# A change to a kernel

A Trainium2 kernel in raw Bass. Each change is traced through the code before it is run; then its result is given, and at the end why.

## The inputs

From the reference program:

~~~python
kernel_name = 'mk_adj_resnorm_d1_adj_r2_4f5836'
_drawn_inputs = setup_inputs
def setup_inputs(seed: int=0):
    np.random.seed(seed)
    _w = jnp.asarray
    def _rec_inputs():
        import jax
        import jax.numpy as jnp
        _gk = jax.random.key(seed)
        x = -0.0005207 + 1.001 * jax.random.normal(jax.random.fold_in(_gk, 1), (4096, 128), jnp.float32)
        _a = jax.random.bernoulli(jax.random.fold_in(_gk, 2), 0.000976562, (4096, 4096))
        _a = jnp.logical_or(_a, jnp.swapaxes(_a, -1, -2))
        _a = jnp.logical_or(_a, jnp.eye(4096, dtype=bool))
        adj = _a.astype(jnp.int32)
        return (x, adj)
    x, adj = _rec_inputs()
    def _L0_gnn_setup():
        import math
        import jax, jax.numpy as jnp
        import numpy as np
        N = 4096
        F_IN = 128
        F_OUT = 128
        key = jax.random.key(seed)
        ks = jax.random.split(key, 9)
        s = 1.0 / math.sqrt(F_IN)
        return {'x': jax.random.normal(ks[0], (N, F_IN), dtype=jnp.float32), 'adj': jax.random.randint(ks[1], (N, N), 0, 2, dtype=jnp.int32), 'Wq': jax.random.uniform(ks[2], (F_OUT, F_IN), jnp.float32, -s, s), 'bq': jax.random.uniform(ks[3], (F_OUT,), jnp.float32, -s, s), 'Wk': jax.random.uniform(ks[4], (F_OUT, F_IN), jnp.float32, -s, s), 'bk': jax.random.uniform(ks[5], (F_OUT,), jnp.float32, -s, s), 'Wv': jax.random.uniform(ks[6], (F_OUT, F_IN), jnp.float32, -s, s), 'bv': jax.random.uniform(ks[7], (F_OUT,), jnp.float32, -s, s)}
    _L0_gnn_all = _L0_gnn_setup()
    _L0_gnn_in = {k: v for k, v in _L0_gnn_all.items() if k in ('Wq', 'bq', 'Wk', 'bk', 'Wv', 'bv')}
    del _L0_gnn_all
    return {'x': x, 'adj': adj, 'L0_gnn_Wq': _L0_gnn_in['Wq'], 'L0_gnn_bq': _L0_gnn_in['bq'], 'L0_gnn_Wk': _L0_gnn_in['Wk'], 'L0_gnn_bk': _L0_gnn_in['bk'], 'L0_gnn_Wv': _L0_gnn_in['Wv'], 'L0_gnn_bv': _L0_gnn_in['bv']}
def setup_inputs(seed=0):
    import zlib
    import numpy as np
    out = dict(_drawn_inputs(seed))
    spreads = {}
    factors = {'L0_gnn_bq': 8.0, 'L0_gnn_bk': 8.0}
    for name, (base, spread) in spreads.items():
        noise = np.random.default_rng([zlib.crc32(name.encode()), seed]).standard_normal(out[name].shape)
        drawn = base * np.exp(spread * noise) if base else spread * noise
        out[name] = jnp.asarray(drawn.astype(out[name].dtype))
    for name, factor in factors.items():
        out[name] = (out[name] * factor).astype(out[name].dtype)
    return out
~~~

## The kernel

This version passes the check below. Parts that the changes do not touch are left out, as marked.

~~~python
import math
from contextlib import ExitStack
import concourse.bass as bass
from concourse import mybir
ALU = mybir.AluOpType
ACT = mybir.ActivationFunctionType
AX_X = mybir.AxisListType.X
F32 = mybir.dt.float32
F16 = mybir.dt.float16
I32 = mybir.dt.int32
P = 128
STEPS = 8
BANK = 512
PIECE = 2 * BANK
MASKED = -9000000000000000.0
EPS = 1e-5
LOG_P_SCALE = 15.0 * math.log(2.0)
DMA_COLS = (PIECE, PIECE)
BY_DMA = len(DMA_COLS)
FIRST_PE = sum(DMA_COLS) // BANK
PE_GROUPS = STEPS - FIRST_PE
T_AT = {4: 6, 5: 7, 6: 8, 7: 10}
PV_ORDER = (4, 5, 6, 0, 1, 7, 2, 3)
Q_AT = (4, 6, 8, 10, 11, 12, 13)
V_AT = range(2, 2 + STEPS)
POOL_OPS = 11
LOW_PARTS = 4
LAST_OPS = 9
WARM_UP = 12
X_CHUNKS = ((0, 1), (1, 2), (2, 3), (3, 4), (4, 6), (6, 8))
HAS_ATT, HAS_Y, HAS_MEAN = 2, 5, 6
def attention_kernel(nc, x, adj, wq, bq, wk, bk, wv, bv, out):
    N, D = x.shape
    TILES = N // P
    PIECES = N // PIECE
    BLOCKS = BANK // P
    SCALE = float(D) ** -0.5
    VW = 2 * D
    assert D == P and N == STEPS * BANK and TILES % 2 == 0
    with ExitStack() as ctx:
        def sb(name, shape, dt):
            return ctx.enter_context(nc.sbuf_tensor(name, shape, dt))
        def psum(name, shape):
            return ctx.enter_context(nc.psum_tensor(name, shape, F32))
        def sem(name):
            return ctx.enter_context(nc.semaphore(name))
        ps_scores = [psum(f"ps_scores{n}", [P, PIECE]) for n in range(2)]
        ps_t = [psum(f"ps_t{n}", [P, BANK]) for n in range(2)]
        ps_out = [psum(f"ps_out{n}", [P, BANK]) for n in range(2)]
        x_rows = sb("x_rows", [P, TILES, D], F32)
        x_t = sb("x_t", [P, N], F32)
        w_rows = sb("w_rows", [P, 3, D], F32)
        w_t = sb("w_t", [P, 3, D], F32)
        b_cols = sb("b_cols", [P, 2], F32)
        bv_rows = sb("bv_rows", [P, D], F32)
        ident = sb("ident", [P, P], F32)
        q_hi = sb("q_hi", [P, N], F16)
        q_lo = sb("q_lo", [P, N], F16)
        k_hi = sb("k_hi", [P, N], F16)
        k_lo = sb("k_lo", [P, N], F16)
# ... lines 61 to 66 left out
        neg_max = sb("neg_max", [P, 2], F32)
        p_hi = sb("p_hi", [P, PE_GROUPS, BANK], F16)
        p_lo = sb("p_lo", [P, PE_GROUPS, BANK], F16)
        p_rows = [sb(f"p_rows{c}", [P, 2 * DMA_COLS[c]], F16) for c in range(BY_DMA)]
        p_turned = [[sb(f"p_turned{c}_{n}", [P, 2 * DMA_COLS[c] // P, P], F16) for n in range(2)] for c in range(BY_DMA)]
        max_raw = sb("max_raw", [P, 2], F32)
        p_sums = sb("p_sums", [P, 2, PIECES], F32)
        p_sum = sb("p_sum", [P, 2], F32)
        recip = sb("recip", [P, 2], F32)
        att2 = sb("att2", [P, 2, 2 * D], F32)
# ... lines 77 to 97 left out
        wv_in = sem("wv_in")
        b_in = sem("b_in")
        bv_in = sem("bv_in")
        x_in = [sem(f"x_in{n}") for n in range(len(X_CHUNKS))]
        consts_set = sem("consts_set")
        ident_set = sem("ident_set")
        wt_ready = sem("wt_ready")
        wt_copied = sem("wt_copied")
        wvt_ready = sem("wvt_ready")
        wvt_copied = sem("wvt_copied")
        xt_ready = sem("xt_ready")
        xt_copied = sem("xt_copied")
        proj_ready = sem("proj_ready")
        proj_hi = sem("proj_hi")
        proj_lo = sem("proj_lo")
        v_ready = sem("v_ready")
# ... lines 114 to 117 left out
        scores_ready = sem("scores_ready")
        masked_ready = sem("masked_ready")
        max_found = sem("max_found")
        max_ready = sem("max_ready")
        exp_done = sem("exp_done")
        pt_ready = sem("pt_ready")
        phi_ready = sem("phi_ready")
# ... lines 125 to 149 left out
        x_tiled = x.rearrange("(t p) d -> p t d", p=P)
        adj_tiled = adj.rearrange("(t p) m -> t p m", p=P)
        out_tiled = out.rearrange("(t p) d -> t p d", p=P)
        def ps_xt(g):
            return ps_scores[g // 2 % 2][:, g % 2 * BANK:(g % 2 + 1) * BANK]
        ps_proj = ps_t + ps_out
        proj = [("q", 0, 3)] + [("k", g, g % 4) for g in range(STEPS)]
        AHEAD = len(proj)
        proj += [("q", g, g % 2) for g in range(1, STEPS)]
        def q_at(t):
            return [AHEAD + Q_AT.index(t)] if t in Q_AT else []
        def v_at(t):
            return [V_AT.index(t)] if t in V_AT else []
        def user_before(n):
            return max([m + 1 for m in range(n) if proj[m][2] == proj[n][2]], default=0)
        def last_user(bank):
            return 1 + max(n for n, p in enumerate(proj) if p[2] == bank)
        def ps_v(g):
            return ps_out[g % 2]
        def pv_count(i, g):
            return STEPS * i + PV_ORDER.index(g) + 1
        def exp_count(i, c):
            return PIECES * i + c + 1
        def bank_of(s, g):
            return (PE_GROUPS * s + g - FIRST_PE) % 2
        LAST = TILES - 1
        LAST_PE = DMA_COLS[0] // BANK
# ... lines 177 to 189 left out
        def _(sp):
            for n, (begin, end) in enumerate(X_CHUNKS):
                tiles = slice(begin * BLOCKS, end * BLOCKS)
                sp.dma_start(x_rows[:, tiles, :], x_tiled[:, tiles, :]).then_inc(x_in[n], 16)
                if n == 2:
                    sp.dma_start(b_cols[:, 0:1], bq.rearrange("(p a) -> p a", a=1)).then_inc(b_in, 16)
                    sp.dma_start(b_cols[:, 1:2], bk.rearrange("(p a) -> p a", a=1)).then_inc(b_in, 16)
            sp.dma_start(bv_rows[:, :], bv.rearrange("(a d) -> a d", a=1).to_broadcast([P, D])).then_inc(bv_in, 16)
            def load_half(i, slot, h, first):
                if not first:
                    sp.wait_ge(masked_ready, PIECES * (i - 2) + 2 * h + 2)
                cols = slice(2 * h * PIECE, 2 * (h + 1) * PIECE)
                sp.dma_start(adj_sb[slot][:, cols], adj_tiled[i, :, cols]).then_inc(adj_in[slot][h], 16)
            def load(i, slot):
                for h in range(2):
                    load_half(i, slot, h, True)
            def store(i, slot):
                sp.wait_ge(pool_done, POOL_OPS * (i + 1))
                sp.dma_start(out_tiled[i], y_out[:, slot, :]).then_inc(stored[slot], 16)
            def turn(i, s, c):
                sp.wait_ge(rows_lo, BY_DMA * i + c + 1)
                sp.sem_inc(turn_begun, 1)
                sp.dma_start_transpose(p_turned[c][s][:, :, :], p_rows[c][:, :]).then_inc(turned[c], 16)
            def period(p, n, head=True, turns_0=True, turns_1=True, stores=True, loads=True):
                if turns_1:
                    turn(p - 2, n, 1)
                if head:
                    load_half(p + 1, 1 - n, 1, False)
                if stores:
                    store(p - 4, n)
                if turns_0:
                    turn(p - 1, 1 - n, 0)
                if loads:
                    load_half(p + 2, n, 0, False)
            load(0, 0)
            load(1, 1)
            period(0, 0, head=False, turns_0=False, turns_1=False, stores=False)
            period(1, 1, turns_1=False, stores=False)
            period(2, 0, stores=False)
            period(3, 1, stores=False)
            with sp.Fori(2, TILES // 2 - 1) as pair:
                for n in range(2):
                    period(2 * pair + n, n)
            period(TILES - 2, 0, loads=False)
            period(TILES - 1, 1, head=False, loads=False)
            turn(LAST - 1, 0, 1)
            store(LAST - 3, 0)
            turn(LAST, 1, 0)
            for i, slot in ((LAST - 2, 1), (LAST - 1, 0)):
                sp.wait_ge(late_done[slot], POOL_OPS)
                sp.dma_start(out_tiled[i], y_out[:, slot, :]).then_inc(stored[slot], 16)
            sp.wait_ge(last_done, LAST_OPS)
            sp.dma_start(out_tiled[TILES - 1], y_out[:, 1, :]).then_inc(stored[1], 16)
            for n in range(2):
                sp.wait_ge(stored[n], 16 * (TILES // 2))
        @block.gpsimd
        def _(pool):
            nc.gpsimd.memset(ident[:, :], 0.0).then_inc(consts_set, 1)
            for n, value in enumerate((-1.0 / D, 1.0 / D, EPS, -0.5, -1.0)):
                nc.gpsimd.memset(stat_consts[:, n:n + 1], value).then_inc(consts_set, 1)
            pool.wait_ge(consts_set, 6)
            nc.gpsimd.affine_select(out=ident[:, :], in_=ident[:, :], compare_op=ALU.not_equal, fill=1.0,
                                    base=0, pattern=[[-1, P]], channel_multiplier=1).then_inc(ident_set, 1)
            for g in range(STEPS):
                rows = slice(g * BLOCKS, (g + 1) * BLOCKS)
                pool.wait_ge(v_copied, 2 * g + 2)
                nc.gpsimd.tensor_tensor(v_parts[:, rows, 0:D], v_sb[:, g % 2], v_parts[:, rows, D:2 * D],
                                        ALU.subtract).then_inc(v_lo, 1)
            def low_rows(i, s, c):
                pool.wait_ge(rows_hi, BY_DMA * i + c + 1)
                w = DMA_COLS[c]
                for b in range(LOW_PARTS):
# ... lines 262 to 298 left out
            def period(p, n, has_rows=True, has_end=True, first=False):
                base = POOL_OPS * (p - 3)
                if has_end:
                    finish_att(p - 3, 1 - n, pool_done, base)
                if has_rows:
                    low_rows(p - 1, 1 - n, 0)
                if has_end:
                    finish_y(p - 3, 1 - n, pool_done, base)
                    finish_mean(p - 3, 1 - n, pool_done, base)
                if has_rows:
                    low_rows(p - 1, 1 - n, 1)
                if has_end:
                    finish_norm(p - 3, 1 - n, pool_done, base, first)
            period(1, 1, has_end=False)
            period(2, 0, has_end=False)
            pool.wait_ge(bv_in, 16)
            period(3, 1, first=True)
            period(4, 0, first=True)
            period(5, 1)
            with pool.Fori(3, TILES // 2) as pair:
                for n in range(2):
# ... lines 320 to 328 left out
            finish_norm(LAST - 1, 0, late_done[0], 0, False)
            pool.wait_ge(last_done, 8)
            nc.gpsimd.tensor_tensor(rstd[:, 1:2], var_eps[:, 1:2], stat_consts[:, 3:4], ALU.pow).then_inc(last_rstd, 1)
        @block.scalar
        def _(act):
            act.dma_start(w_rows[:, 0, :], wq).then_inc(w_in, 16)
            act.dma_start(w_rows[:, 1, :], wk).then_inc(w_in, 16)
            act.dma_start(w_rows[:, 2, :], wv).then_inc(wv_in, 16)
            def copy_x(g):
                act.wait_ge(xt_ready, g + 1)
                nc.scalar.activation(x_t[:, g * BANK:(g + 1) * BANK], ps_xt(g), ACT.Copy).then_inc(xt_copied, 1)
            def high_of_projection(n):
                which, g, bank = proj[n]
                cols = slice(g * BANK, (g + 1) * BANK)
                act.wait_ge(proj_ready, n + 1)
                if which == "k":
                    ins = nc.scalar.activation(k_hi[:, cols], ps_proj[bank][:, :], ACT.Identity, bias=b_cols[:, 1:2])
                else:
                    ins = nc.scalar.activation(q_hi[:, cols], ps_proj[bank][:, :], ACT.Identity, bias=b_cols[:, 0:1])
                ins.then_inc(proj_hi, 1)
            def copy_v(g):
                act.wait_ge(v_ready, g + 1)
                if g >= 2:
                    act.wait_ge(v_lo, g - 1)
                v = ps_v(g)[:, :].rearrange("p (b d) -> p b d", d=D)
                nc.scalar.activation(v_sb[:, g % 2], v, ACT.Copy).then_inc(v_copied, 1)
                nc.scalar.activation(v_parts[:, g * BLOCKS:(g + 1) * BLOCKS, D:2 * D], v, ACT.Copy).then_inc(v_copied, 1)
            copy_x(0)
            act.wait_ge(wt_ready, 1)
            nc.scalar.activation(w_t[:, 0:2, :], ps_t[0][:, 0:2 * D].rearrange("p (n d) -> p n d", d=D), ACT.Copy).then_inc(wt_copied, 1)
            copy_x(1)
            act.wait_ge(b_in, 16 * 2)
            high_of_projection(0)
            for g in range(2, STEPS + 2):
                if g < STEPS:
                    copy_x(g)
                if g == 2:
                    act.wait_ge(wvt_ready, 1)
                    nc.scalar.activation(w_t[:, 2, :], ps_out[0][:, 0:D], ACT.Copy).then_inc(wvt_copied, 1)
                high_of_projection(g - 1)
            def exp_piece(i, s, c, first):
                if c == 0:
                    act.wait_ge(max_ready, i + 1)
                    if not first:
                        act.wait_ge(recip_ready, i - 1)
                cols = slice(c * PIECE, (c + 1) * PIECE)
                nc.scalar.activation(s_sb[s][:, cols], s_sb[s][:, cols], ACT.Exp,
                                     bias=neg_max[:, s:s + 1], accum_out=p_sums[:, s, c:c + 1]).then_inc(exp_done, 1)
            def high_part(i, s, g, first):
                k = g - FIRST_PE
# ... lines 379 to 405 left out
            def last_high_part(g):
                act.wait_ge(last_pt, g - LAST_PE + 1)
                act.wait_ge(pv_done, STEPS * LAST)
                nc.scalar.activation(last_high(g), last_ps[g], ACT.Copy).then_inc(last_hi_act, 1)
            def period(p, n, has_1=True, has_2=True, has_3=True, warm=True):
                for j in range(STEPS):
                    if not warm and j % 2 == 1 and has_1:
                        exp_piece(p - 1, 1 - n, j // 2, True)
                    if not warm:
                        for g in v_at(STEPS * p + j):
                            copy_v(g)
                        for m in q_at(STEPS * p + j):
                            high_of_projection(m)
                    for g in range(FIRST_PE, STEPS):
                        if T_AT[g] + 1 == j + STEPS and has_2:
                            high_part(p - 2, n, g, not warm and p == 2)
                        if T_AT[g] + 1 == j and has_1:
                            high_part(p - 1, 1 - n, g, not warm and p == 1)
                    if j == 2 and has_1:
                        high_rows(p - 1, 1 - n, 0, not warm and p == 1)
                    if j == 6 and has_1:
                        high_rows(p - 1, 1 - n, 1, not warm and p == 1)
                    if warm and j % 2 == 1 and has_1:
                        exp_piece(p - 1, 1 - n, j // 2, False)
                    if j == 1 and has_3:
                        attention(p - 3, 1 - n)
                    if j == 3 and has_3:
                        elu_exp(p - 3, 1 - n, pool_done, POOL_OPS * (p - 3))
                    if j == 5 and has_3:
                        row_sum(p - 3, 1 - n, pool_done, POOL_OPS * (p - 3))
                    if j == 7 and has_3:
                        square_sum(p - 3, 1 - n, pool_done, POOL_OPS * (p - 3))
# ... lines 438 to 461 left out
            square_sum(LAST - 1, 0, late_done[0], 0)
            act.wait_ge(last_done, 3)
            nc.scalar.activation(exp_neg[:, 1, :], neg[:, 1, :], ACT.Exp).then_inc(last_exp, 1)
        @block.vector
        def _(dve):
            def low_of_projection(n):
                which, g, bank = proj[n]
                cols = slice(g * BANK, (g + 1) * BANK)
                dve.wait_ge(proj_hi, n + 1)
                if which == "k":
                    ins = nc.vector.scalar_tensor_tensor(out=k_lo[:, cols], in0=ps_proj[bank][:, :], scalar=b_cols[:, 1:2],
                                                         in1=k_hi[:, cols], op0=ALU.add, op1=ALU.subtract)
                else:
                    ins = nc.vector.scalar_tensor_tensor(out=q_lo[:, cols], in0=ps_proj[bank][:, :], scalar=b_cols[:, 0:1],
                                                         in1=q_hi[:, cols], op0=ALU.add, op1=ALU.subtract)
                ins.then_inc(proj_lo, 1)
            def mask_piece(i, s, c):
                cols = slice(c * PIECE, (c + 1) * PIECE)
                dve.wait_ge(adj_in[s][c // 2], 8 * (i - s) + 16)
                nc.vector.tensor_scalar(mask_sb[s][:, cols], adj_sb[s][:, cols], 0.0, MASKED / SCALE,
                                        ALU.is_le, ALU.mult).then_inc(mask_ready, 1)
            def masked_piece(i, s, c, first):
                cols = slice(c * PIECE, (c + 1) * PIECE)
# ... lines 485 to 495 left out
            def row_max(i, s):
                dve.wait_ge(masked_ready, PIECES * (i + 1))
                nc.vector.tensor_reduce(max_raw[:, s:s + 1], max_parts[:, s, :], AX_X, ALU.max,
                                        negate=True).then_inc(max_found, 1)
                dve.wait_ge(max_found, i + 1)
                nc.vector.tensor_scalar(neg_max[:, s:s + 1], max_raw[:, s:s + 1], LOG_P_SCALE, None,
                                        ALU.add).then_inc(max_ready, 1)
            def low_part(i, s, g):
                k = g - FIRST_PE
                dve.wait_ge(phi_ready, PE_GROUPS * i + k + 1)
                nc.vector.tensor_tensor(p_lo[:, k, :], ps_t[bank_of(s, g)][:, :], p_hi[:, k, :],
                                        ALU.subtract).then_inc(plo_ready, 1)
            def reciprocal(i, s):
                dve.wait_ge(exp_done, PIECES * (i + 1))
                nc.vector.tensor_reduce(p_sum[:, s:s + 1], p_sums[:, s, :], AX_X, ALU.add).then_inc(psum_found, 1)
                dve.wait_ge(psum_found, i + 1)
                nc.vector.reciprocal(recip[:, s:s + 1], p_sum[:, s:s + 1]).then_inc(recip_ready, 1)
# ... lines 513 to 527 left out
            def finish_last(i, s):
# ... lines 529 to 546 left out
                dve.wait_ge(last_done, 5)
                nc.vector.bn_stats(moment_parts[:, :], y[:, s, :]).then_inc(last_done, 1)
                dve.wait_ge(last_done, 6)
                nc.vector.bn_aggr(moments[:, :], moment_parts[:, :]).then_inc(last_done, 1)
                dve.wait_ge(last_done, 7)
                nc.vector.tensor_scalar(var_eps[:, one], moments[:, 1:2], EPS, None, ALU.add).then_inc(last_done, 1)
                dve.wait_ge(last_rstd, 1)
                dve.wait_ge(stored[s], 16 * (i // 2))
                nc.vector.tensor_scalar(y_out[:, s, :], y[:, s, :], moments[:, 0:1], rstd[:, one],
                                        ALU.subtract, ALU.mult).then_inc(last_done, 1)
            def period(p, n, has_scores=True, has_1=True, has_2=True, warm=True, makes_mask=True):
                for j in range(STEPS):
                    for g in range(FIRST_PE, STEPS):
                        if T_AT[g] + 1 == j + STEPS and has_2:
                            low_part(p - 2, n, g)
                        if T_AT[g] + 1 == j and has_1:
                            low_part(p - 1, 1 - n, g)
                    if j % 2 == 1 and has_scores:
                        masked_piece(p, n, j // 2, not warm and p < 2)
                    if j == 7 and has_scores:
                        row_max(p, n)
                    if j == 1 and has_2:
                        reciprocal(p - 2, n)
                    if j == 1 and has_scores:
                        mask_piece(p, n, 3)
                    if j in (3, 5, 7) and has_scores and makes_mask:
                        mask_piece(p + 1, 1 - n, j // 2 - 1)
                    if not warm:
                        for m in q_at(STEPS * p + j):
                            low_of_projection(m)
            for n in range(AHEAD):
                low_of_projection(n)
                if n > AHEAD - PIECES:
                    mask_piece(0, 0, n - AHEAD + PIECES - 1)
            period(0, 0, has_1=False, has_2=False, warm=False)
            period(1, 1, has_2=False, warm=False)
            with dve.Fori(1, TILES // 2 - 1) as pair:
                for n in range(2):
                    period(2 * pair + n, n)
            period(TILES - 2, 0)
# ... lines 587 to 598 left out
            finish_last(LAST, 1)
        @block.tensor
        def _(pe):
            def project(n):
                which, g, bank = proj[n]
                if user_before(n):
                    pe.wait_ge(proj_lo, user_before(n))
                nc.tensor.matmul(ps_proj[bank][:, :], w_t[:, "qk".index(which), :], x_t[:, g * BANK:(g + 1) * BANK],
                                 start=True, stop=True).then_inc(proj_ready, 1)
            def project_v(g):
                if g < 2:
                    pe.wait_ge(proj_lo, last_user(2 + g))
                else:
                    pe.wait_ge(v_copied, 2 * g - 2)
                for b in range(BLOCKS):
                    t = g * BLOCKS + b
                    last = nc.tensor.matmul(ps_v(g)[:, b * D:(b + 1) * D], x_t[:, t * P:(t + 1) * P], w_t[:, 2, :],
                                            start=True, stop=True)
                last.then_inc(v_ready, 1)
            def transpose_x(g):
                for n, (begin, end) in enumerate(X_CHUNKS):
                    if g == begin:
                        pe.wait_ge(x_in[n], 16)
                if g >= 4:
                    pe.wait_ge(xt_copied, g - 3)
                for b in range(BLOCKS):
                    last = nc.tensor.transpose(ps_xt(g)[:, b * P:(b + 1) * P], x_rows[:, g * BLOCKS + b, :], ident[:, :])
                last.then_inc(xt_ready, 1)
            pe.wait_ge(ident_set, 1)
            for n in range(WARM_UP):
                nc.tensor.transpose(ps_t[1][:, n % BLOCKS * P:(n % BLOCKS + 1) * P], ident[:, :], ident[:, :])
            transpose_x(0)
            pe.wait_ge(w_in, 16 * 2)
            for n in range(2):
                last = nc.tensor.transpose(ps_t[0][:, n * D:(n + 1) * D], w_rows[:, n, :], ident[:, :])
            last.then_inc(wt_ready, 1)
            transpose_x(1)
            pe.wait_ge(wt_copied, 1)
            pe.wait_ge(xt_copied, 1)
            project(0)
            project(1)
            pe.wait_ge(wv_in, 16)
            nc.tensor.transpose(ps_out[0][:, 0:D], w_rows[:, 2, :], ident[:, :]).then_inc(wvt_ready, 1)
            for g in range(2, STEPS + 1):
                if g < STEPS:
                    transpose_x(g)
                pe.wait_ge(xt_copied, g)
                if g == 3:
                    pe.wait_ge(wvt_copied, 1)
                project(g)
            def scores(i, j, first):
                c = j // 2
                place = ps_scores[c % 2][:, j % 2 * BANK:(j % 2 + 1) * BANK]
                cols = slice(j * BANK, (j + 1) * BANK)
                rows = bass.ds(i * P, P)
                if j % 2 == 0 and not (first and c < 2):
                    pe.wait_ge(masked_ready, PIECES * i + c - 1)
                if first:
                    pe.wait_ge(proj_lo, j + 2)
                nc.tensor.matmul(place, q_hi[:, rows], k_hi[:, cols], start=True, stop=False)
                nc.tensor.matmul(place, q_hi[:, rows], k_lo[:, cols], start=False, stop=False)
                last = nc.tensor.matmul(place, q_lo[:, rows], k_hi[:, cols], start=False, stop=True)
                if j % 2 == 1:
                    last.then_inc(scores_ready, 1)
            def transposes(i, s, g, first):
                k = g - FIRST_PE
                bank = bank_of(s, g)
                pe.wait_ge(exp_done, exp_count(i, g // 2))
                if first and k < 2:
                    pe.wait_ge(proj_lo, last_user(bank))
                else:
                    pe.wait_ge(plo_ready, PE_GROUPS * i + k - 1)
                for b in range(BLOCKS):
                    kb = g * BLOCKS + b
                    last = nc.tensor.transpose(ps_t[bank][:, b * P:(b + 1) * P], s_sb[s][:, kb * P:(kb + 1) * P], ident[:, :])
                last.then_inc(pt_ready, 1)
            def values(i, s, g, first):
                if g >= FIRST_PE:
# ... lines 677 to 705 left out
            def last_values(g):
# ... lines 707 to 712 left out
                for b in range(BLOCKS):
# ... lines 714 to 717 left out
                    last = nc.tensor.matmul(ps_out[1][:, D:2 * D], last_low(g)[:, rows], v_parts[:, k, D:2 * D],
                                            start=False, stop=(k == TILES - 1))
                last.then_inc(last_pv, 1)
            def period(p, n, has_scores=True, has_1=True, has_2=True, warm=True, first=False):
                for j in range(STEPS):
                    if has_scores:
                        scores(p, j, not warm and p == 0)
                    if not warm:
                        for g in v_at(STEPS * p + j):
                            project_v(g)
                        for m in q_at(STEPS * p + j):
                            project(m)
                    for g in range(FIRST_PE, STEPS):
                        if T_AT[g] == j + STEPS and has_2:
                            transposes(p - 2, n, g, False)
                        if T_AT[g] == j and has_1:
                            transposes(p - 1, 1 - n, g, not warm)
                    if has_2:
                        values(p - 2, n, PV_ORDER[j], first)
            period(0, 0, has_1=False, has_2=False, warm=False)
            period(1, 1, has_2=False, warm=False)
            pe.wait_ge(proj_lo, len(proj))
            pe.wait_ge(v_lo, STEPS)
            period(2, 0, first=True)
            period(3, 1)
# ... lines 743 to 760 left out
_INS = ["x", "adj", "L0_gnn_Wq", "L0_gnn_bq", "L0_gnn_Wk", "L0_gnn_bk", "L0_gnn_Wv", "L0_gnn_bv"]
def kernel(**inputs):
# ... lines 763 to 767 left out
    for name in _INS:
        a = _np.ascontiguousarray(inputs[name])
        arrays[f"in_{name}_dram"] = a
        args.append(nc.dram_tensor(f"in_{name}_dram", a.shape, mybir.dt.from_np(a.dtype), kind="ExternalInput").ap())
    out = nc.dram_tensor("out_0_dram", inputs["x"].shape, F32, kind="ExternalOutput").ap()
# ... lines 773 to 776 left out
~~~

## The check

Each version is built for the chip and then run in the instruction-level simulator with its race detector on. The run must end, and the outputs must be finite and agree with the reference within bounds. A version can fail by a data race, a semaphore race, a deadlock, NaN or inf, wrong values, a read of memory that it has not written, or a refusal by the build. The simulator fills memory that was never written with NaN and refuses most reads of bytes that still belong to an earlier tile.

## Change 1, to the kernel above

~~~diff
--- before.py
+++ after.py
@@ -22,7 +22,10 @@
 T_AT = {4: 6, 5: 7, 6: 8, 7: 10}
 PV_ORDER = (4, 5, 6, 0, 1, 7, 2, 3)
 Q_AT = (4, 6, 8, 10, 11, 12, 13)
-V_AT = range(2, 2 + STEPS)
+V_AT = (3, 3, 3, 4, 5, 6, 7, 8)
+X_BY_DVE = (1, 2, 3)
+X_FIRST = 6
+X_AT = {6: 3, 7: 3}
 POOL_OPS = 11
 LOW_PARTS = 4
 LAST_OPS = 9
@@ -50,7 +53,15 @@
         x_rows = sb("x_rows", [P, TILES, D], F32)
         x_t = sb("x_t", [P, N], F32)
         w_rows = sb("w_rows", [P, 3, D], F32)
-        w_t = sb("w_t", [P, 3, D], F32)
+        w_qk = sb("w_qk", [P, D], F32)
+        wv_t = sb("wv_t", [P, D], F32)
+        bq_k = sb("bq_k", [P, 1], F32)
+        bk_wide = sb("bk_wide", [P, P], F32)
+        row_w = sb("row_w", [P, D], F32)
+        row_b = sb("row_b", [P, 1], F32)
+        row_raw = sb("row_raw", [P, TILES], F32)
+        row_bias = sb("row_bias", [P, TILES], F32)
+        row_prod = sb("row_prod", [P, 2, BLOCKS, D], F32)
         b_cols = sb("b_cols", [P, 2], F32)
         bv_rows = sb("bv_rows", [P, D], F32)
         ident = sb("ident", [P, P], F32)
@@ -70,6 +81,8 @@
         p_rows = [sb(f"p_rows{c}", [P, 2 * DMA_COLS[c]], F16) for c in range(BY_DMA)]
         p_turned = [[sb(f"p_turned{c}_{n}", [P, 2 * DMA_COLS[c] // P, P], F16) for n in range(2)] for c in range(BY_DMA)]
         max_raw = sb("max_raw", [P, 2], F32)
+        max_log = sb("max_log", [P, 2], F32)
+        max_full = sb("max_full", [P, 2], F32)
         p_sums = sb("p_sums", [P, 2, PIECES], F32)
         p_sum = sb("p_sum", [P, 2], F32)
         recip = sb("recip", [P, 2], F32)
@@ -101,12 +114,20 @@
         x_in = [sem(f"x_in{n}") for n in range(len(X_CHUNKS))]
         consts_set = sem("consts_set")
         ident_set = sem("ident_set")
-        wt_ready = sem("wt_ready")
-        wt_copied = sem("wt_copied")
+        wide_set = sem("wide_set")
+        fold_ready = sem("fold_ready")
+        fold_copied = sem("fold_copied")
+        row_ready = sem("row_ready")
+        row_copied = sem("row_copied")
+        row_multiplied = sem("row_multiplied")
+        row_done = sem("row_done")
         wvt_ready = sem("wvt_ready")
         wvt_copied = sem("wvt_copied")
         xt_ready = sem("xt_ready")
         xt_copied = sem("xt_copied")
+        xt_copied_dve = sem("xt_copied_dve")
+        k_hi_made = sem("k_hi_made")
+        k_lo_made = sem("k_lo_made")
         proj_ready = sem("proj_ready")
         proj_hi = sem("proj_hi")
         proj_lo = sem("proj_lo")
@@ -118,6 +139,8 @@
         scores_ready = sem("scores_ready")
         masked_ready = sem("masked_ready")
         max_found = sem("max_found")
+        log_added = sem("log_added")
+        full_found = sem("full_found")
         max_ready = sem("max_ready")
         exp_done = sem("exp_done")
         pt_ready = sem("pt_ready")
@@ -150,20 +173,31 @@
         x_tiled = x.rearrange("(t p) d -> p t d", p=P)
         adj_tiled = adj.rearrange("(t p) m -> t p m", p=P)
         out_tiled = out.rearrange("(t p) d -> t p d", p=P)
+        ps_four = ps_t + ps_out
         def ps_xt(g):
-            return ps_scores[g // 2 % 2][:, g % 2 * BANK:(g % 2 + 1) * BANK]
-        ps_proj = ps_t + ps_out
-        proj = [("q", 0, 3)] + [("k", g, g % 4) for g in range(STEPS)]
-        AHEAD = len(proj)
-        proj += [("q", g, g % 2) for g in range(1, STEPS)]
+            return ps_four[g if g < 4 else g % 2][:, :]
+        ps_fold = ps_scores[1]
+        FOLD, FOLD_B, WV, ROW, ROW_B = (slice(a, b) for a, b in ((0, D), (D, D + 1), (2 * D, 3 * D), (BANK, BANK + D),
+                                                              (BANK + D, BANK + D + 1)))
+        def ps_q(g):
+            return ps_scores[0][:, BANK:PIECE] if g == 0 else ps_t[g % 2][:, :]
+        by_act = [g for g in range(STEPS) if g not in X_BY_DVE]
+        def wait_x_copied(engine, g):
+            if g in X_BY_DVE:
+                engine.wait_ge(xt_copied_dve, X_BY_DVE.index(g) + 1)
+            else:
+                engine.wait_ge(xt_copied, by_act.index(g) + 1)
+        def wait_x_free(engine, g):
+            wait_x_copied(engine, g)
+            engine.wait_ge(k_lo_made, g + 1)
+        def wait_x_in(engine, g):
+            for n, (begin, end) in enumerate(X_CHUNKS):
+                if begin <= g < end:
+                    engine.wait_ge(x_in[n], 16)
         def q_at(t):
-            return [AHEAD + Q_AT.index(t)] if t in Q_AT else []
+            return [1 + Q_AT.index(t)] if t in Q_AT else []
         def v_at(t):
-            return [V_AT.index(t)] if t in V_AT else []
-        def user_before(n):
-            return max([m + 1 for m in range(n) if proj[m][2] == proj[n][2]], default=0)
-        def last_user(bank):
-            return 1 + max(n for n, p in enumerate(proj) if p[2] == bank)
+            return [g for g in range(STEPS) if V_AT[g] == t]
         def ps_v(g):
             return ps_out[g % 2]
         def pv_count(i, g):
@@ -250,6 +284,17 @@
             pool.wait_ge(consts_set, 6)
             nc.gpsimd.affine_select(out=ident[:, :], in_=ident[:, :], compare_op=ALU.not_equal, fill=1.0,
                                     base=0, pattern=[[-1, P]], channel_multiplier=1).then_inc(ident_set, 1)
+            def row_terms(g):
+                rows = slice(g * BLOCKS, (g + 1) * BLOCKS)
+                pool.wait_ge(row_copied, 2)
+                wait_x_in(pool, g)
+                if g >= 2:
+                    pool.wait_ge(row_done, 2 * g - 2)
+                nc.gpsimd.tensor_tensor(row_prod[:, g % 2], x_rows[:, rows, :],
+                                        row_w[:, :].rearrange("p (a d) -> p a d", a=1).to_broadcast([P, BLOCKS, D]),
+                                        ALU.mult).then_inc(row_multiplied, 1)
+            for g in (0, 1):
+                row_terms(g)
             for g in range(STEPS):
                 rows = slice(g * BLOCKS, (g + 1) * BLOCKS)
                 pool.wait_ge(v_copied, 2 * g + 2)
@@ -310,9 +355,15 @@
                 if has_end:
                     finish_norm(p - 3, 1 - n, pool_done, base, first)
             period(1, 1, has_end=False)
+            for g in (2, 3):
+                row_terms(g)
             period(2, 0, has_end=False)
+            for g in (4, 5):
+                row_terms(g)
             pool.wait_ge(bv_in, 16)
             period(3, 1, first=True)
+            for g in (6, 7):
+                row_terms(g)
             period(4, 0, first=True)
             period(5, 1)
             with pool.Fori(3, TILES // 2) as pair:
@@ -337,15 +388,13 @@
             def copy_x(g):
                 act.wait_ge(xt_ready, g + 1)
                 nc.scalar.activation(x_t[:, g * BANK:(g + 1) * BANK], ps_xt(g), ACT.Copy).then_inc(xt_copied, 1)
-            def high_of_projection(n):
-                which, g, bank = proj[n]
-                cols = slice(g * BANK, (g + 1) * BANK)
-                act.wait_ge(proj_ready, n + 1)
-                if which == "k":
-                    ins = nc.scalar.activation(k_hi[:, cols], ps_proj[bank][:, :], ACT.Identity, bias=b_cols[:, 1:2])
-                else:
-                    ins = nc.scalar.activation(q_hi[:, cols], ps_proj[bank][:, :], ACT.Identity, bias=b_cols[:, 0:1])
-                ins.then_inc(proj_hi, 1)
+            def high_of_k(g):
+                act.wait_ge(xt_ready, g + 1)
+                nc.scalar.activation(k_hi[:, g * BANK:(g + 1) * BANK], ps_xt(g), ACT.Copy).then_inc(k_hi_made, 1)
+            def high_of_q(g):
+                act.wait_ge(proj_ready, g + 1)
+                act.wait_ge(fold_copied, 2)
+                nc.scalar.activation(q_hi[:, g * BANK:(g + 1) * BANK], ps_q(g), ACT.Identity, bias=bq_k[:, 0:1]).then_inc(proj_hi, 1)
             def copy_v(g):
                 act.wait_ge(v_ready, g + 1)
                 if g >= 2:
@@ -354,18 +403,16 @@
                 nc.scalar.activation(v_sb[:, g % 2], v, ACT.Copy).then_inc(v_copied, 1)
                 nc.scalar.activation(v_parts[:, g * BLOCKS:(g + 1) * BLOCKS, D:2 * D], v, ACT.Copy).then_inc(v_copied, 1)
             copy_x(0)
-            act.wait_ge(wt_ready, 1)
-            nc.scalar.activation(w_t[:, 0:2, :], ps_t[0][:, 0:2 * D].rearrange("p (n d) -> p n d", d=D), ACT.Copy).then_inc(wt_copied, 1)
-            copy_x(1)
-            act.wait_ge(b_in, 16 * 2)
-            high_of_projection(0)
-            for g in range(2, STEPS + 2):
-                if g < STEPS:
-                    copy_x(g)
-                if g == 2:
-                    act.wait_ge(wvt_ready, 1)
-                    nc.scalar.activation(w_t[:, 2, :], ps_out[0][:, 0:D], ACT.Copy).then_inc(wvt_copied, 1)
-                high_of_projection(g - 1)
+            high_of_k(0)
+            high_of_k(1)
+            high_of_q(0)
+            high_of_k(2)
+            high_of_k(3)
+            act.wait_ge(wvt_ready, 1)
+            nc.scalar.activation(wv_t[:, :], ps_fold[:, WV], ACT.Copy).then_inc(wvt_copied, 1)
+            for g in range(4, STEPS):
+                high_of_k(g)
+                copy_x(g)
             def exp_piece(i, s, c, first):
                 if c == 0:
                     act.wait_ge(max_ready, i + 1)
@@ -415,7 +462,7 @@
                         for g in v_at(STEPS * p + j):
                             copy_v(g)
                         for m in q_at(STEPS * p + j):
-                            high_of_projection(m)
+                            high_of_q(m)
                     for g in range(FIRST_PE, STEPS):
                         if T_AT[g] + 1 == j + STEPS and has_2:
                             high_part(p - 2, n, g, not warm and p == 2)
@@ -464,17 +511,24 @@
             nc.scalar.activation(exp_neg[:, 1, :], neg[:, 1, :], ACT.Exp).then_inc(last_exp, 1)
         @block.vector
         def _(dve):
-            def low_of_projection(n):
-                which, g, bank = proj[n]
+            def low_of_q(g):
                 cols = slice(g * BANK, (g + 1) * BANK)
-                dve.wait_ge(proj_hi, n + 1)
-                if which == "k":
-                    ins = nc.vector.scalar_tensor_tensor(out=k_lo[:, cols], in0=ps_proj[bank][:, :], scalar=b_cols[:, 1:2],
-                                                         in1=k_hi[:, cols], op0=ALU.add, op1=ALU.subtract)
-                else:
-                    ins = nc.vector.scalar_tensor_tensor(out=q_lo[:, cols], in0=ps_proj[bank][:, :], scalar=b_cols[:, 0:1],
-                                                         in1=q_hi[:, cols], op0=ALU.add, op1=ALU.subtract)
-                ins.then_inc(proj_lo, 1)
+                dve.wait_ge(proj_hi, g + 1)
+                nc.vector.scalar_tensor_tensor(out=q_lo[:, cols], in0=ps_q(g), scalar=bq_k[:, 0:1],
+                                               in1=q_hi[:, cols], op0=ALU.add, op1=ALU.subtract).then_inc(proj_lo, 1)
+            def row_sums(g):
+                rows = slice(g * BLOCKS, (g + 1) * BLOCKS)
+                dve.wait_ge(row_multiplied, g + 1)
+                nc.vector.tensor_reduce(row_raw[:, rows], row_prod[:, g % 2], AX_X, ALU.add).then_inc(row_done, 1)
+                dve.wait_ge(row_done, 2 * g + 1)
+                nc.vector.tensor_scalar(row_bias[:, rows], row_raw[:, rows], row_b[:, 0:1], None, ALU.add).then_inc(row_done, 1)
+            def low_of_k(g):
+                cols = slice(g * BANK, (g + 1) * BANK)
+                dve.wait_ge(k_hi_made, g + 1)
+                nc.vector.tensor_tensor(k_lo[:, cols], ps_xt(g), k_hi[:, cols], ALU.subtract).then_inc(k_lo_made, 1)
+            def copy_x(g):
+                dve.wait_ge(xt_ready, g + 1)
+                nc.vector.tensor_copy(x_t[:, g * BANK:(g + 1) * BANK], ps_xt(g)).then_inc(xt_copied_dve, 1)
             def mask_piece(i, s, c):
                 cols = slice(c * PIECE, (c + 1) * PIECE)
                 dve.wait_ge(adj_in[s][c // 2], 8 * (i - s) + 16)
@@ -498,8 +552,15 @@
                 nc.vector.tensor_reduce(max_raw[:, s:s + 1], max_parts[:, s, :], AX_X, ALU.max,
                                         negate=True).then_inc(max_found, 1)
                 dve.wait_ge(max_found, i + 1)
-                nc.vector.tensor_scalar(neg_max[:, s:s + 1], max_raw[:, s:s + 1], LOG_P_SCALE, None,
-                                        ALU.add).then_inc(max_ready, 1)
+                nc.vector.tensor_scalar(max_log[:, s:s + 1], max_raw[:, s:s + 1], LOG_P_SCALE, None,
+                                        ALU.add).then_inc(log_added, 1)
+                dve.wait_ge(log_added, i + 1)
+                dve.wait_ge(row_done, 2 * (i // BLOCKS + 1) if isinstance(i, int) else 2 * STEPS)
+                nc.vector.tensor_tensor(max_full[:, s:s + 1], max_log[:, s:s + 1], row_bias[:, bass.ds(i, 1)],
+                                        ALU.subtract).then_inc(full_found, 1)
+                dve.wait_ge(full_found, i + 1)
+                nc.vector.scalar_tensor_tensor(out=neg_max[:, s:s + 1], in0=row_bias[:, bass.ds(i, 1)], scalar=max_full[:, s:s + 1],
+                                               in1=max_log[:, s:s + 1], op0=ALU.add, op1=ALU.min).then_inc(max_ready, 1)
             def low_part(i, s, g):
                 k = g - FIRST_PE
                 dve.wait_ge(phi_ready, PE_GROUPS * i + k + 1)
@@ -554,7 +615,7 @@
                 dve.wait_ge(stored[s], 16 * (i // 2))
                 nc.vector.tensor_scalar(y_out[:, s, :], y[:, s, :], moments[:, 0:1], rstd[:, one],
                                         ALU.subtract, ALU.mult).then_inc(last_done, 1)
-            def period(p, n, has_scores=True, has_1=True, has_2=True, warm=True, makes_mask=True):
+            def period(p, n, has_scores=True, has_1=True, has_2=True, warm=True, makes_mask=True, rows_at={}):
                 for j in range(STEPS):
                     for g in range(FIRST_PE, STEPS):
                         if T_AT[g] + 1 == j + STEPS and has_2:
@@ -567,20 +628,45 @@
                         row_max(p, n)
                     if j == 1 and has_2:
                         reciprocal(p - 2, n)
-                    if j == 1 and has_scores:
-                        mask_piece(p, n, 3)
-                    if j in (3, 5, 7) and has_scores and makes_mask:
-                        mask_piece(p + 1, 1 - n, j // 2 - 1)
+                    if has_scores and not warm and p == 0:
+                        for c in ((1,), (2, 3), (), ())[j // 2] if j % 2 == 1 else ():
+                            mask_piece(0, 0, c)
+                        for c in ((), (), (0,), (1, 2))[j // 2] if j % 2 == 1 else ():
+                            mask_piece(1, 1, c)
+                    elif has_scores:
+                        if j == 1:
+                            mask_piece(p, n, 3)
+                        if j in (3, 5, 7) and makes_mask:
+                            mask_piece(p + 1, 1 - n, j // 2 - 1)
+                    if j in rows_at:
+                        row_sums(rows_at[j])
                     if not warm:
                         for m in q_at(STEPS * p + j):
-                            low_of_projection(m)
-            for n in range(AHEAD):
-                low_of_projection(n)
-                if n > AHEAD - PIECES:
-                    mask_piece(0, 0, n - AHEAD + PIECES - 1)
-            period(0, 0, has_1=False, has_2=False, warm=False)
-            period(1, 1, has_2=False, warm=False)
-            with dve.Fori(1, TILES // 2 - 1) as pair:
+                            low_of_q(m)
+            dve.wait_ge(b_in, 16 * 2)
+            nc.vector.tensor_copy(bk_wide[:, :], b_cols[:, 1:2].to_broadcast([P, P])).then_inc(wide_set, 1)
+            dve.wait_ge(fold_ready, 1)
+            nc.vector.tensor_copy(w_qk[:, :], ps_fold[:, FOLD]).then_inc(fold_copied, 1)
+            nc.vector.tensor_copy(bq_k[:, 0:1], ps_fold[:, FOLD_B]).then_inc(fold_copied, 1)
+            low_of_k(0)
+            low_of_k(1)
+            low_of_q(0)
+            copy_x(1)
+            low_of_k(2)
+            copy_x(2)
+            low_of_k(3)
+            dve.wait_ge(row_ready, 1)
+            nc.vector.tensor_scalar(row_w[:, :], ps_fold[:, ROW], SCALE, None, ALU.mult).then_inc(row_copied, 1)
+            nc.vector.tensor_scalar(row_b[:, 0:1], ps_fold[:, ROW_B], SCALE, None, ALU.mult).then_inc(row_copied, 1)
+            copy_x(3)
+            for g in range(4, STEPS):
+                low_of_k(g)
+            mask_piece(0, 0, 0)
+            period(0, 0, has_1=False, has_2=False, warm=False, rows_at={5: 0})
+            period(1, 1, has_2=False, warm=False, rows_at={4: 1})
+            for p in range(2, 6):
+                period(p, p % 2, rows_at={2: {2: 2, 6: 3}, 3: {2: 4, 6: 5}, 4: {2: 6, 6: 7}}.get(p, {}))
+            with dve.Fori(3, TILES // 2 - 1) as pair:
                 for n in range(2):
                     period(2 * pair + n, n)
             period(TILES - 2, 0)
@@ -599,28 +685,32 @@
             finish_last(LAST, 1)
         @block.tensor
         def _(pe):
-            def project(n):
-                which, g, bank = proj[n]
-                if user_before(n):
-                    pe.wait_ge(proj_lo, user_before(n))
-                nc.tensor.matmul(ps_proj[bank][:, :], w_t[:, "qk".index(which), :], x_t[:, g * BANK:(g + 1) * BANK],
+            def project_q(g):
+                if g == 0:
+                    pe.wait_ge(fold_copied, 1)
+                elif g < 3:
+                    wait_x_free(pe, 6 + g % 2)
+                else:
+                    pe.wait_ge(proj_lo, g - 1)
+                wait_x_copied(pe, g)
+                nc.tensor.matmul(ps_q(g), w_qk[:, :], x_t[:, g * BANK:(g + 1) * BANK],
                                  start=True, stop=True).then_inc(proj_ready, 1)
             def project_v(g):
                 if g < 2:
-                    pe.wait_ge(proj_lo, last_user(2 + g))
+                    wait_x_free(pe, 2 + g)
+                    pe.wait_ge(wvt_copied, 1)
                 else:
                     pe.wait_ge(v_copied, 2 * g - 2)
+                wait_x_copied(pe, g)
                 for b in range(BLOCKS):
                     t = g * BLOCKS + b
-                    last = nc.tensor.matmul(ps_v(g)[:, b * D:(b + 1) * D], x_t[:, t * P:(t + 1) * P], w_t[:, 2, :],
+                    last = nc.tensor.matmul(ps_v(g)[:, b * D:(b + 1) * D], x_t[:, t * P:(t + 1) * P], wv_t[:, :],
                                             start=True, stop=True)
                 last.then_inc(v_ready, 1)
             def transpose_x(g):
-                for n, (begin, end) in enumerate(X_CHUNKS):
-                    if g == begin:
-                        pe.wait_ge(x_in[n], 16)
+                wait_x_in(pe, g)
                 if g >= 4:
-                    pe.wait_ge(xt_copied, g - 3)
+                    wait_x_free(pe, g % 2 if g < 6 else g - 2)
                 for b in range(BLOCKS):
                     last = nc.tensor.transpose(ps_xt(g)[:, b * P:(b + 1) * P], x_rows[:, g * BLOCKS + b, :], ident[:, :])
                 last.then_inc(xt_ready, 1)
@@ -629,23 +719,20 @@
                 nc.tensor.transpose(ps_t[1][:, n % BLOCKS * P:(n % BLOCKS + 1) * P], ident[:, :], ident[:, :])
             transpose_x(0)
             pe.wait_ge(w_in, 16 * 2)
-            for n in range(2):
-                last = nc.tensor.transpose(ps_t[0][:, n * D:(n + 1) * D], w_rows[:, n, :], ident[:, :])
-            last.then_inc(wt_ready, 1)
+            nc.tensor.matmul(ps_fold[:, FOLD], w_rows[:, 0, :], w_rows[:, 1, :], start=True, stop=True)
+            pe.wait_ge(b_in, 16 * 2)
+            nc.tensor.matmul(ps_fold[:, FOLD_B], w_rows[:, 1, :], b_cols[:, 0:1], start=True, stop=True).then_inc(fold_ready, 1)
             transpose_x(1)
-            pe.wait_ge(wt_copied, 1)
-            pe.wait_ge(xt_copied, 1)
-            project(0)
-            project(1)
+            project_q(0)
+            transpose_x(2)
             pe.wait_ge(wv_in, 16)
-            nc.tensor.transpose(ps_out[0][:, 0:D], w_rows[:, 2, :], ident[:, :]).then_inc(wvt_ready, 1)
-            for g in range(2, STEPS + 1):
-                if g < STEPS:
-                    transpose_x(g)
-                pe.wait_ge(xt_copied, g)
-                if g == 3:
-                    pe.wait_ge(wvt_copied, 1)
-                project(g)
+            nc.tensor.transpose(ps_fold[:, WV], w_rows[:, 2, :], ident[:, :]).then_inc(wvt_ready, 1)
+            transpose_x(3)
+            pe.wait_ge(wide_set, 1)
+            nc.tensor.matmul(ps_fold[:, ROW], bk_wide[:, :], w_rows[:, 0, :], start=True, stop=True)
+            nc.tensor.matmul(ps_fold[:, ROW_B], bk_wide[:, :], b_cols[:, 0:1], start=True, stop=True).then_inc(row_ready, 1)
+            for g in range(4, X_FIRST):
+                transpose_x(g)
             def scores(i, j, first):
                 c = j // 2
                 place = ps_scores[c % 2][:, j % 2 * BANK:(j % 2 + 1) * BANK]
@@ -654,7 +741,13 @@
                 if j % 2 == 0 and not (first and c < 2):
                     pe.wait_ge(masked_ready, PIECES * i + c - 1)
                 if first:
-                    pe.wait_ge(proj_lo, j + 2)
+                    pe.wait_ge(k_lo_made, j + 1)
+                    if j == 0:
+                        pe.wait_ge(proj_lo, 1)
+                    if j == 2:
+                        pe.wait_ge(wvt_copied, 1)
+                        pe.wait_ge(fold_copied, 2)
+                        pe.wait_ge(row_copied, 2)
                 nc.tensor.matmul(place, q_hi[:, rows], k_hi[:, cols], start=True, stop=False)
                 nc.tensor.matmul(place, q_hi[:, rows], k_lo[:, cols], start=False, stop=False)
                 last = nc.tensor.matmul(place, q_lo[:, rows], k_hi[:, cols], start=False, stop=True)
@@ -665,7 +758,7 @@
                 bank = bank_of(s, g)
                 pe.wait_ge(exp_done, exp_count(i, g // 2))
                 if first and k < 2:
-                    pe.wait_ge(proj_lo, last_user(bank))
+                    pe.wait_ge(proj_lo, STEPS - (bank + 1) % 2)
                 else:
                     pe.wait_ge(plo_ready, PE_GROUPS * i + k - 1)
                 for b in range(BLOCKS):
@@ -725,8 +818,12 @@
                     if not warm:
                         for g in v_at(STEPS * p + j):
                             project_v(g)
+                        if p == 0:
+                            for g in range(X_FIRST, STEPS):
+                                if X_AT[g] == j:
+                                    transpose_x(g)
                         for m in q_at(STEPS * p + j):
-                            project(m)
+                            project_q(m)
                     for g in range(FIRST_PE, STEPS):
                         if T_AT[g] == j + STEPS and has_2:
                             transposes(p - 2, n, g, False)
@@ -736,7 +833,7 @@
                         values(p - 2, n, PV_ORDER[j], first)
             period(0, 0, has_1=False, has_2=False, warm=False)
             period(1, 1, has_2=False, warm=False)
-            pe.wait_ge(proj_lo, len(proj))
+            pe.wait_ge(proj_lo, STEPS)
             pe.wait_ge(v_lo, STEPS)
             period(2, 0, first=True)
             period(3, 1)
~~~

### Trace

1. Hunks in the diff's order.
   - Constants: `V_AT = (3, 3, 3, 4, 5, 6, 7, 8)`, `X_BY_DVE`, `X_FIRST = 6`, `X_AT = {6: 3, 7: 3}`.
   - SBUF: `w_t` goes; `w_qk`, `wv_t`, `bq_k`, `bk_wide`, `row_*`, `max_log`, `max_full` arrive.
   - Semaphores: `wt_*` become `wide_set`, fold, row, `k_hi_made`, `k_lo_made`, `xt_copied_dve`, `log_added`, `full_found`.
   - Helpers: `ps_xt` moves to the four banks `ps_t + ps_out`; `ps_fold` is `ps_scores[1]`; `ps_q(0)` is the second bank of `ps_scores[0]`; `q_at` and `v_at` change.
   - Pool: `row_terms`.
   - ACT: `high_of_k`, `high_of_q`, and a new set-up sequence.
   - DVE: `low_of_k`, `low_of_q`, `row_sums`, `copy_x`, a longer `row_max`, moved masks, two more unrolled pairs.
   - PE: folded matmuls, `project_q`, new waits, and `transpose_x(6)` and `transpose_x(7)` moved into period 0.

2. Does the algebra hold? `matmul(ps_fold[:, FOLD], w_rows[:, 0, :], w_rows[:, 1, :])` is lhsT.T @ rhs, so Wq^T Wk, 128x128. `project_q` then gives Wk^T Wq x^T, matched against raw x as keys. `FOLD_B` is Wk^T bq, applied as the bias `bq_k`. The term left out, q·bk, is constant along a row and cancels in the softmax. `ROW` and `ROW_B` form it for `row_bias`, which `row_max` subtracts and adds back under a `min`, so `neg_max` stays close to `max_log`. The values are sound.

3. Operands and first writes. Pool's multiply reads `x_rows` and `row_w`, both SBUF. It waits on `row_copied` 2 and on the x chunk. `row_prod` slot g % 2 is reused only after `row_done` 2g-2, which is the pair of increments of g-2. `wv_t` is written by ACT and read after `wvt_copied`. `bq_k` is read by ACT after `fold_copied` 2 and by DVE, its writer, after `proj_hi`, which follows that ACT read's wait. `bk_wide` is guarded by `wide_set`. No unwritten read appears here.

4. PSUM reuse in set-up. `transpose_x(4)` writes `ps_four[0]`, last used by group 0; `wait_x_free(pe, 0)` needs `xt_copied` 1 and `k_lo_made` 1. Group 5 needs `xt_copied_dve` 1 and `k_lo_made` 2. Groups 6 and 7 wait for groups 4 and 5. These banks are handed over in order. `scores(0, 2)` waits for all readers of `ps_fold`, and `scores(0, 0)` waits for `proj_lo` 1, which precedes the overwrite of `ps_q(0)` at j = 1.

5. Bank sharing. The `WV` transpose writes columns 256 to 383 of the bank from which DVE reads `FOLD_B`. PE has waited only for `fold_copied` 1 in `project_q(0)`, so the `bq_k` copy is not ordered before it. A whole `project_q(0)` and `transpose_x(2)` lie between, so an overlap is improbable in time, but no wait forbids it. Likewise, for g >= 4, ACT runs `copy_x(g)` after `high_of_k(g)` while DVE's `low_of_k(g)` reads the same bank once `k_hi_made` is g+1. The Trainium skill's page on PSUM counts ACT and DVE reads of one bank and quadrant as a collision. Both stay open as possible conflicts.

6. Do the moved transposes and the moved V projections fit the order of ACT's queue? PE in period 0 at j = 3 issues, in order: `scores(0, 3)`; then `for g in v_at(STEPS * p + j): project_v(g)`; then, under `p == 0`, `transpose_x(6)` and `transpose_x(7)`. `v_at(3)` is `[0, 1, 2]`, because `V_AT` holds 3 in its first three places.
   - `project_v(0)` waits for `wait_x_free(pe, 2)` and `wvt_copied` 1; both are met in set-up.
   - `project_v(1)` waits for group 3 in the same way.
   - `project_v(2)` has g = 2 and takes the else branch: `pe.wait_ge(v_copied, 2 * g - 2)`, so `v_copied` >= 2.

7. Who raises `v_copied`? Only ACT's `copy_v`, twice a call. `copy_v(0)` is called in ACT's `period` under `if not warm`, at step 3 of period 0. Before any period, ACT runs the set-up loop `for g in range(4, STEPS): high_of_k(g); copy_x(g)`, so g = 4, 5, 6, 7. This set-up text is printed without a gap from `copy_x(0)` to `def exp_piece`, and contains no `copy_v` call.

8. What lets that loop finish? `high_of_k(6)` has `act.wait_ge(xt_ready, g + 1)`, so `xt_ready` >= 7. `xt_ready` rises only by `last.then_inc(xt_ready, 1)` in `transpose_x`, one a group. Set-up issues groups 0 to 3 and `for g in range(4, X_FIRST)`, so 4 and 5: the count is 6. The seventh increment needs `transpose_x(6)`, which stands after `project_v(2)` in PE's stream.

9. Might PE pass `project_v(2)` by reordering? The skill's page on TensorE allows only weight loads to be pulled ahead; matmuls start in program order, and a transpose is a matmul. The wait itself stands in PE's instruction stream ahead of `transpose_x(6)`. ACT's queue is strict FIFO, so `copy_v(0)` cannot pass `high_of_k(6)`. Hence PE holds at `v_copied` >= 2 with value 0, and ACT holds at `xt_ready` >= 7 with value 6.

10. Does another engine break the ring? Pool waits for `v_copied` 2 in its own V loop and raises `v_lo` only afterwards. DVE reaches `low_of_k(6)`, waits for `k_hi_made` 7 and has 6. SP only moves x, adjacency and biases here. None increments `v_copied` or `xt_ready`. The ring depends on no timing.

11. Is the ring reached? `scores(0, 0)` to `scores(0, 3)` need `k_lo_made` up to 4, `proj_lo` 1, `wvt_copied` 1, `fold_copied` 2 and `row_copied` 2. ACT and DVE supply these before their group 6 work: `low_of_k(0)` to `(3)` and the row copies precede `low_of_k(4)`. Pieces 0 and 1 of `scores` skip the `masked_ready` wait by `first and c < 2`. PE therefore arrives at `project_v(2)`.

12. Left-out parts such as `masked_piece`, `attention` and `high_part` are reached by ACT and DVE only after this set-up, so they do not bear on the ring.

13. Weighing: the bank overlaps of step 5 are possible and depend on timing or on how strictly same-bank reads are judged. The ring between `project_v(2)` on PE and `high_of_k(6)` on ACT is certain on every schedule. The forecast is a deadlock in period 0, step 3, with a reported bank conflict as the lesser possibility.

Verdict before the run: it deadlocks (chance of passing: 3 in 100).

### Result

The version failed with a data race.

~~~text
PsumBankConflict: PSUM bank conflict (core 0): PE WRITE(ps_scores1) and the earlier DVE READ(ps_scores1) both use PSUM bank 2, partitions 0-31, and nothing orders them: the earlier instruction is DVE instruction #3 and engine PE is only synchronized with DVE instructions through #2.
Prior Instruction I-982 : DVE TensorCopy out=[dt.float32@bq_k_set:[[1, 128], [1, 1]]] in=[dt.float32@ps_scores1_set+128:[[1024, 128], [1, 1]]]  update:S[fold_copied]++1
Current Instruction I-1695 :  PE Matmult wait:S[wv_in]>=16 out=[dt.float32@ps_scores1_set+256:[[1024, 128], [1, 128]]] in=[dt.float32@ident_set:[[128, 128], [1, 128]], dt.float32@w_rows_set+256:[[384, 128], [1, 128]]] start_tensor_calc=True stop_tensor_calc=True is_transpose=True tile_size=(128, 128) tile_position=(0, 0)  update:S[wvt_ready]++1
~~~

## Trying a fix

Step 5 found it: `I-1695` is the `WV` transpose and `I-982`, DVE #3, is the `bq_k` copy; PE's `fold_copied` 1 covers only #2. PE needs count 2. Step 5's ACT/DVE reads and the ring of steps 6 to 9 need reordering too.

~~~diff
--- before.py
+++ after.py
@@ -412,6 +412,6 @@
             nc.scalar.activation(wv_t[:, :], ps_fold[:, WV], ACT.Copy).then_inc(wvt_copied, 1)
             for g in range(4, STEPS):
+                copy_x(g)
                 high_of_k(g)
-                copy_x(g)
             def exp_piece(i, s, c, first):
                 if c == 0:
@@ -727,4 +727,5 @@
             transpose_x(2)
             pe.wait_ge(wv_in, 16)
+            pe.wait_ge(fold_copied, 2)
             nc.tensor.transpose(ps_fold[:, WV], w_rows[:, 2, :], ident[:, :]).then_inc(wvt_ready, 1)
             transpose_x(3)
@@ -817,10 +818,10 @@
                         scores(p, j, not warm and p == 0)
                     if not warm:
-                        for g in v_at(STEPS * p + j):
-                            project_v(g)
                         if p == 0:
                             for g in range(X_FIRST, STEPS):
                                 if X_AT[g] == j:
                                     transpose_x(g)
+                        for g in v_at(STEPS * p + j):
+                            project_v(g)
                         for m in q_at(STEPS * p + j):
                             project_q(m)
~~~

The `WV` write now follows both fold copies. For g >= 4, `k_hi_made` follows ACT's `copy_x`, so DVE reads the bank afterwards. `transpose_x(6)` and `transpose_x(7)` precede `project_v(2)`, need only groups 4 and 5, and let ACT reach `copy_v(0)`. No count changes. The remaining risk is a fault in left-out lines or in the new `row_max` and `row_terms` that the early stop hid; the printed waits give none. Chance of passing: 84 in 100.

The patched version passed the check.

The passing run confirms the three edits together; none was tested alone, and the patched version was not run on a chip. The patch cures the fault and keeps the change. It gives up the freedom to write `WV` beside the `bq_k` copy and to project V before groups 6 and 7. Count 2 in `project_q(0)` would serve too. "need only groups 4 and 5" is false: both transposes also wait for `x_in[5]`.

## Why change 1 failed

The rule is in the message and on the skill page on PSUM: accesses by two engines to one bank and quadrant must be ordered, whichever columns they touch. In the kernel before the change, the value weights were transposed into `ps_out[0]`, away from the query and key weights in `ps_t[0]`.

The ring has its own rule: no instruction may wait for work that another engine does only after a later instruction of the same queue. Before the change, every `transpose_x` stood in set-up, ahead of the first `project_v`.

On a chip a simultaneous access raises an error, by the skill page. PE has a 512-column matmul and a transpose group first, so whether the two would meet is not run.

The trace in hindsight. Step 5 held the real pair and its missing wait, but said "so an overlap is improbable in time", and step 13 ranked it "the lesser possibility". That assumed the check judges timing. The message's ground is that "nothing orders them", not an overlap in time. The pair also stands in set-up, ahead of the ring in period 0, so it is met first.

The ring of steps 6 to 10 follows from the printed code, but no run showed it alone. The patched version puts `transpose_x(6)` and `transpose_x(7)` before `project_v(2)`, which removes it, and ran to its end.

The second overlap of step 5, ACT's `copy_x(g)` beside DVE's `low_of_k(g)`, also follows from the code. No run shows whether the check would have reported it. The patched version puts `copy_x(g)` before `high_of_k(g)`, whose `k_hi_made` DVE awaits, and so orders the two.

To carry over. When a change packs several results into one PSUM bank, check for each later access whether its waits cover every earlier access of that bank and quadrant by another engine, not only accesses to the bytes it needs; a missing order in set-up can be reported before a deadlock that comes later.
